# A change to a kernel

A Trainium2 kernel in Tile for eight cores. Each change is traced through the code before it is run; then its result is given, and at the end why.

## The inputs

From the reference program:

~~~python
kernel_name = 'mk_conv_preact_d2_conv_nchw32_r2_8fecf5'
~~~

The reference program's inputs, by name, type and shape, before any split over the cores:

~~~text
x: bfloat16 [8, 32, 192, 192]
L0_conv_w_off: bfloat16 [64, 32, 3, 3]
L0_conv_b_off: bfloat16 [64]
L0_conv_w_dcn: bfloat16 [32, 32, 3, 3]
L0_conv_b_dcn: bfloat16 [32]
L1_conv_w1: bfloat16 [32, 64]
L1_conv_b1: bfloat16 [64]
L1_conv_w2: bfloat16 [64, 288]
L1_conv_b2: bfloat16 [288]
~~~

## The kernel

This version passes the check below.

~~~python
import contextlib
import ml_dtypes
import numpy as np
from concourse import mybir
import concourse.bass as bass
from concourse.libnrt import PhysicalAddress, get_dma_mask_from_physical, logical_to_physical_core_id
BF = mybir.dt.bfloat16
F32 = mybir.dt.float32
A = mybir.AluOpType
AF = mybir.ActivationFunctionType
AX = mybir.AxisListType
BR = 25
W = 192
WP = 194
SHIFT = 92
CH = [(0, 5)] + [(5 + 4 * i, 4) for i in range(5)]
XG = [(2 * i, 2) for i in range(5)] + [(10, 1), (11, 1), (12, 1)]
ORDER = [5, 0, 1, 2, 3, 4]
SG = [(2 * i, 2) for i in range(10)] + [(20, 1), (21, 2), (23, 2)]
HW = W * W
def input_shard_spec():
    return {"x": (("core_a", "core_b"), None, None, None)}
def _const_tables():
    p = np.arange(128)
    ch = p % 32
    gm = (ch[:, None] // 2 == ch[None, :] // 2).astype(np.float32)
    cm = (ch[:, None] == ch[None, :]).astype(np.float32)
    ie = np.zeros((128, 2, 2, 2, 32), np.float32)
    for rt in range(2):
        for k in range(2):
            for c in range(32):
                for par in range(2):
                    ie[rt * 64 + k * 32 + c, par, k, par, c] = 1
    perm = np.zeros((128, 64), np.float32)
    for o in range(64):
        perm[o, (o % 2) * 32 + o // 2] = 1
    idn = np.zeros((128, 32), np.float32)
    for g in range(4):
        idn[g * 32:(g + 1) * 32] = np.eye(32)
    mk = np.zeros((128, 3, 2, 2, 32), np.float32)
    for rt in range(2):
        for pi in range(2):
            for c in range(32):
                for d in range(2):
                    for po in range(2):
                        rin = (-2 if d == 0 else 0) + pi
                        rout = -1 + po
                        kh = rin - rout + 1
                        if 0 <= kh < 3:
                            mk[rt * 64 + pi * 32 + c, kh, d, po, c] = 1
    cb = np.concatenate([a.reshape(128, -1) for a in (ie, perm, idn, mk)], axis=1).astype(ml_dtypes.bfloat16)
    cf = np.concatenate([gm, cm], axis=1)
    return cf, cb
def _core_tables():
    t = np.zeros((8, 128, 96), np.float32)
    p = np.arange(128)
    for pid in range(8):
        q = pid % 2
        pm = np.zeros((8, 2), np.float32)
        pm[(pid // 2) * 2:(pid // 2) * 2 + 2] = 1
        t[pid, :, 0:16] = pm.reshape(-1)
        m = np.zeros((128, 8, 2), np.float32)
        for pp in range(128):
            rt, par = pp // 64, (pp // 32) % 2
            for gi, (p0, n) in enumerate(XG):
                for k in range(2):
                    b = 2 * rt + k
                    own = []
                    for i in range(p0, p0 + n):
                        r = 2 * i + par
                        L = 25 * b + r
                        own.append(r < 25 and (L < 96 if q == 0 else L >= 4))
                    assert all(own) or not any(own)
                    m[pp, gi, k] = own[0]
        t[pid, :, 16:32] = m.reshape(128, 16)
        m = np.zeros((128, 13, 2), np.float32)
        mc = np.zeros((128, 13, 2), np.float32)
        for pp in range(128):
            b = pp // 32
            for gi, (r0, n) in enumerate(SG):
                own = [(25 * b + r < 96 if q == 0 else 25 * b + r >= 4) for r in range(r0, r0 + n)]
                assert all(own) or not any(own)
                m[pp, gi, :] = own[0]
                mc[pp, gi, :] = own[0] * n * 96
        t[pid, :, 32:58] = m.reshape(128, 26)
        t[pid, :, 58:84] = mc.reshape(128, 26)
    return t
def kernel(tc, ins, outs):
    nc = tc.nc
    x = ins["x"]
    out = outs[0]
    V, S, G, T = nc.vector, nc.scalar, nc.gpsimd, nc.tensor
    cf_np, cb_np = _const_tables()
    cf_d = nc.inline_tensor(cf_np, name="cf_tab")
    cb_d = nc.inline_tensor(cb_np, name="cb_tab")
    ct_d = nc.inline_tensor(_core_tables(), name="core_tab")
    NCB = cb_np.shape[1]
    land = nc.dram_tensor("land", [8, 32, W, W], BF)
    pid = nc.partition_id()
    R0 = (pid % 2) * SHIFT
    with contextlib.ExitStack() as es:
        const = es.enter_context(tc.tile_pool(name="const", bufs=1))
        big = es.enter_context(tc.tile_pool(name="big", bufs=1))
        big2 = es.enter_context(tc.tile_pool(name="big2", bufs=2))
        small = es.enter_context(tc.tile_pool(name="small", bufs=2))
        psO = es.enter_context(tc.tile_pool(name="psO", bufs=2, space=bass.MemoryType.PSUM))
        psS = es.enter_context(tc.tile_pool(name="psS", bufs=1, space=bass.MemoryType.PSUM))
        psC = es.enter_context(tc.tile_pool(name="psC", bufs=1, space=bass.MemoryType.PSUM))
        setup_cm = tc.tile_pool(name="setup", bufs=1)
        setup = setup_cm.__enter__()
        def psum_small():
            return psC.tile([128, 2, 512], F32, name="psc")
        xe_t = []
        def load_xe(w):
            xe = big2.tile([128, 27, W], BF, name="xe")
            xe_t.append(xe)
            for (lo, hi) in ((-1, 14), (14, 26)):
                for b in range(4):
                    a0, a1 = max(lo, 0 if b == 0 else lo), (min(hi, 25) if b == 3 else hi)
                    nc.sync.dma_start(out=xe[b * 32:(b + 1) * 32, a0 + 1:a1 + 1, :], in_=x[w][:, bass.ds(R0 + 25 * b + a0, a1 - a0), :])
        XC = {}
        for ci, (r0, n) in enumerate(CH):
            for w in range(2):
                if ci == 5 or w == 0:
                    XC[w, ci] = big.tile([128, 4, n, WP], BF, name="xc%d_%d" % (ci, w))
                else:
                    XC[w, ci] = XC[0, ci]
        def load_xw(w, ci):
            r0, n = CH[ci]
            t = XC[w, ci]
            for b in range(4):
                for d in range(3):
                    lo, hi = r0, r0 + n
                    if d == 0 and b == 0 and lo == 0:
                        lo = 1
                    if d == 2 and b == 3 and hi == 25:
                        hi = 24
                    nc.sync.dma_start(out=t[d * 32:(d + 1) * 32, b, lo - r0:hi - r0, 1:193],
                                      in_=x[w][:, bass.ds(R0 + 25 * b + lo + d - 1, hi - lo), :])
        load_xe(0)
        ct = const.tile([128, 96], F32, name="ct")
        nc.sync.dma_start(out=ct[:], in_=ct_d[bass.ds(nc.sync.partition_id(), 1)].rearrange("a p f -> (a p) f"))
        cf = const.tile([128, 256], F32, name="cf")
        nc.sync.dma_start(out=cf[:], in_=cf_d[:, :])
        cb = const.tile([128, NCB], BF, name="cb")
        nc.sync.dma_start(out=cb[:], in_=cb_d[:, :])
        wn_o = setup.tile([64, 288], BF, name="wn_o")
        nc.sync.dma_start(out=wn_o[:], in_=ins["L0_conv_w_off"].rearrange("o c a b -> o (c a b)"))
        wn_d = setup.tile([32, 288], BF, name="wn_d")
        nc.sync.dma_start(out=wn_d[:], in_=ins["L0_conv_w_dcn"].rearrange("o c a b -> o (c a b)"))
        load_xw(0, 5)
        bb = setup.tile([32, 12], BF, name="bb")
        nc.sync.dma_start(out=bb[:, 0:2], in_=ins["L0_conv_b_off"].rearrange("(c t) -> c t", t=2))
        nc.sync.dma_start(out=bb[:, 2:3], in_=ins["L0_conv_b_dcn"].rearrange("(c t) -> c t", t=1))
        nc.sync.dma_start(out=bb[:, 3:12], in_=ins["L1_conv_b2"].rearrange("(c t) -> c t", t=9))
        w1b = setup.tile([32, 64], BF, name="w1b")
        nc.sync.dma_start(out=w1b[:], in_=ins["L1_conv_w1"][:, :])
        w2b = setup.tile([64, 288], BF, name="w2b")
        nc.sync.dma_start(out=w2b[:], in_=ins["L1_conv_w2"][:, :])
        b1b = setup.tile([64, 1], BF, name="b1b")
        nc.sync.dma_start(out=b1b[:], in_=ins["L1_conv_b1"].rearrange("(p o) -> p o", o=1))
        load_xw(0, 0)
        load_xe(1)
        for ci in (1, 2, 3, 4):
            load_xw(0, ci)
        load_xw(1, 5)
        GM, CM = cf[:, 0:128], cf[:, 128:256]
        o = 0
        IE = cb[:, o:o + 256]; o += 256
        PERM = cb[0:64, o:o + 64]; o += 64
        IDN = cb[:, o:o + 32]; o += 32
        MK = cb[:, o:o + 384]; o += 384
        DXM = big.tile([128, 23, WP], BF, name="DXM")
        DXYM = big.tile([128, 22, WP], BF, name="DXYM")
        DYM = big.tile([128, 22, W], BF, name="DYM")
        D5 = [(big.tile([128, 6, WP], BF, name="DX5_%d" % w), big.tile([128, 5, WP], BF, name="DXY5_%d" % w),
               big.tile([128, 5, W], BF, name="DY5_%d" % w)) for w in range(2)]
        st_t = big.tile([128, 2, 14, WP], BF, name="S")
        x1_t = [big.tile([128, 2, 14, WP], BF, name="x1_%d" % w) for w in range(2)]
        ot = big.tile([128, 2, 2, 8, W], BF, name="ot")
        junk = big.tile([128, 9 * W], BF, name="junk")
        zt = const.tile([128, 200], BF, name="zt")
        b12 = const.tile([128, 12], F32, name="b12")
        b1f = const.tile([64, 1], F32, name="b1f")
        w1f = const.tile([32, 64], F32, name="w1f")
        w2f = const.tile([64, 9, 4, 32], BF, name="w2f")
        Wo0 = const.tile([96, 3, 64], BF, name="Wo0")
        Wd0 = const.tile([128, 2, 3, 64], BF, name="Wd0")
        msk = {"a": ct[:, 32:58].rearrange("p (g h) -> p g h", h=2), "ac": ct[:, 58:84].rearrange("p (g h) -> p g h", h=2)}
        M0, M5 = ct[:, 32:33], ct[:, 32 + 24:32 + 25]
        def act_sums(xe, a, i, r0, n):
            S.activation(out=junk[:, 0:n * W], in_=xe[:, r0 + 1:r0 + 1 + n, :].rearrange("p r w -> p (r w)"), func=AF.Identity, accum_out=a[:, 0, i:i + 1])
            S.activation(out=junk[:, 0:n * W], in_=xe[:, r0 + 1:r0 + 1 + n, :].rearrange("p r w -> p (r w)"), func=AF.Square, accum_out=a[:, 1, i:i + 1])
        MINE = []
        def stats_first(w):
            xe = xe_t[w]
            a = small.tile([128, 2, 4], F32, name="asum")
            mine = small.tile([128, 2], F32, name="mine")
            if w == 0:
                act_sums(xe, a, 0, 14, 7)
                act_sums(xe, a, 1, 21, 4)
                NG = 7
                st = small.tile([128, NG, 2, 3], F32, name="st")
                for gi, (r0, n) in enumerate(SG[:NG]):
                    V.bn_stats(st[:, gi, :, :].rearrange("p a b -> p (a b)"), xe[:, r0 + 1:r0 + 1 + n, :].rearrange("p r w -> p (r w)"))
                s1 = small.tile([128, 3, NG * 2], F32, name="s1")
                mk1, mkc = msk["a"][:, 0:NG], msk["ac"][:, 0:NG]
                sv = s1[:].rearrange("p a (g h) -> p a g h", h=2)
                V.tensor_tensor(out=sv[:, 0], in0=st[:, :, :, 1], in1=mkc, op=A.mult)
                V.tensor_tensor(out=sv[:, 1], in0=sv[:, 0], in1=st[:, :, :, 1], op=A.mult)
                V.tensor_tensor(out=sv[:, 2], in0=st[:, :, :, 2], in1=mk1, op=A.mult)
                V.tensor_tensor(out=s1[:, 1, :], in0=s1[:, 1, :], in1=s1[:, 2, :], op=A.add)
                V.tensor_reduce(out=mine[:], in_=s1[:, 0:2, :], axis=AX.X, op=A.add)
                V.tensor_tensor(out=mine[:], in0=mine[:], in1=a[:, :, 0], op=A.add)
                V.scalar_tensor_tensor(out=mine[:], in0=a[:, :, 1], scalar=M5, in1=mine[:], op0=A.mult, op1=A.add)
            else:
                for i, (r0, n) in enumerate(((0, 4), (4, 8), (12, 9), (21, 4))):
                    act_sums(xe, a, i, r0, n)
                    yield
                V.tensor_tensor(out=mine[:], in0=a[:, :, 1], in1=a[:, :, 2], op=A.add)
                V.scalar_tensor_tensor(out=mine[:], in0=a[:, :, 0], scalar=M0, in1=mine[:], op0=A.mult, op1=A.add)
                V.scalar_tensor_tensor(out=mine[:], in0=a[:, :, 3], scalar=M5, in1=mine[:], op0=A.mult, op1=A.add)
            MINE.append(mine)
        def edge_rows(w):
            xe = xe_t[w]
            S.copy(xe[0:32, 0, :], xe[0:32, 2, :])
            S.copy(xe[96:128, 26, :], xe[96:128, 24, :])
        def exchange(mine, nm):
            every = small.tile([128, 8, 2], F32, name="every" + nm, bufs=1)
            with tc.collective(replica_groups=[list(range(8))], shared_outs=[every[:]], sems=1) as cc:
                cc.remote_dma_broadcast_einops(every[:], mine[:], remote_sem=cc.sems[0], repeat="R p f -> S p R f")
                cc.wait_inc(cc.sems[0], 16, acquire=[every[:]])
            return every
        def total(every):
            tmp = small.tile([128, 8, 2], F32, name="ex_tmp")
            V.tensor_tensor(out=tmp[:], in0=every[:], in1=ct[:, 0:16].rearrange("p (r f) -> p r f", f=2), op=A.mult)
            tot = small.tile([128, 2], F32, name="ex_tot")
            V.tensor_reduce(out=tot[:], in_=tmp[:].rearrange("p r f -> p f r"), axis=AX.X, op=A.add)
            return tot
        I32 = mybir.dt.int32
        def moments(pg, n):
            me = small.tile([128, 2], F32, name="me")
            V.tensor_scalar(out=me[:], in0=pg, scalar1=1.0 / n, scalar2=None, op0=A.mult)
            nm2 = small.tile([128, 1], F32, name="nm2")
            V.scalar_tensor_tensor(out=nm2[:], in0=me[:, 0:1], scalar=me[:, 0:1], in1=me[:, 1:2], op0=A.mult, op1=A.subtract)
            var = small.tile([128, 1], F32, name="var")
            V.tensor_scalar(out=var[:], in0=nm2[:], scalar1=-1.0, scalar2=1e-5, op0=A.mult, op1=A.add)
            rstd = small.tile([128, 1], F32, name="rstd")
            V.tensor_scalar(out=rstd[:].bitcast(I32), in0=var[:].bitcast(I32), scalar1=1, scalar2=None, op0=A.logical_shift_right)
            V.tensor_scalar(out=rstd[:].bitcast(I32), in0=rstd[:].bitcast(I32), scalar1=-1, scalar2=0x5F3759DF, op0=A.mult, op1=A.add)
            nt = small.tile([128, 1], F32, name="nt")
            for _ in range(3):
                V.tensor_scalar(out=nt[:], in0=rstd[:], scalar1=var[:, 0:1], scalar2=rstd[:, 0:1], op0=A.mult, op1=A.mult)
                V.tensor_scalar(out=nt[:], in0=nt[:], scalar1=-0.5, scalar2=1.5, op0=A.mult, op1=A.add)
                V.tensor_scalar(out=rstd[:], in0=rstd[:], scalar1=nt[:, 0:1], scalar2=None, op0=A.mult)
            mb = small.tile([128, 1], BF, name="mb")
            S.copy(mb[:], me[:, 0:1])
            mf = small.tile([128, 1], F32, name="mf")
            S.copy(mf[:], mb[:])
            return me, rstd, mb, mf
        def fill(eng, dst, val, shape):
            p0, p1 = shape[0]
            f = shape[1]
            if f[0] == 2:
                src = zt[p0:p1, 0:f[1]]
            else:
                src = zt[p0:p1, 0:f[1] * f[2]].rearrange("p (a b) -> p a b", b=f[2])
            if eng is S:
                S.activation(out=dst, in_=src, func=AF.Identity, bias=val[p0:p1, 0:1], scale=1.0)
            else:
                eng.tensor_scalar(out=dst, in0=src, scalar1=val[p0:p1, 0:1], scalar2=None, op0=A.add)
        NORM = {}
        def fold_first(w, tot):
            pg = psum_small()
            T.matmul(pg[:, 0, 0:2], lhsT=GM, rhs=tot[:], start=True, stop=True)
            yield
            me, rstd, mb, mf = moments(pg[:, 0, 0:2], 2.0 * HW)
            Wo = small.tile([96, 3, 64], BF, name="Wo")
            V.tensor_scalar(out=Wo[:], in0=Wo0[:], scalar1=rstd[0:96, 0:1], scalar2=None, op0=A.mult)
            Wd = small.tile([128, 2, 3, 64], BF, name="Wd")
            V.tensor_scalar(out=Wd[:], in0=Wd0[:], scalar1=rstd[:, 0:1], scalar2=None, op0=A.mult)
            yield
            pb = psum_small()
            for b in range(4):
                for xy in range(2):
                    for kw in range(3):
                        T.matmul(pb[b * 32:(b + 1) * 32, 0, xy:xy + 1], lhsT=Wo[:, kw, xy * 32:(xy + 1) * 32], rhs=mb[0:96, :], start=kw == 0, stop=kw == 2)
            for rt in range(2):
                for i in range(6):
                    T.matmul(pb[rt * 64:(rt + 1) * 64, 1, 0:1], lhsT=Wd[0:64, i // 3, i % 3, :], rhs=mb[0:64, :], start=i == 0, stop=i == 5)
            yield
            bo = small.tile([128, 2], F32, name="bo")
            V.tensor_tensor(out=bo[:], in0=b12[:, 0:2], in1=pb[:, 0, 0:2], op=A.subtract)
            V.tensor_scalar(out=bo[:], in0=bo[:], scalar1=0.5, scalar2=None, op0=A.mult)
            bd = small.tile([128, 1], F32, name="bd")
            V.tensor_tensor(out=bd[:], in0=b12[:, 2:3], in1=pb[:, 1, 0:1], op=A.subtract)
            NORM[w] = (Wo, Wd, bo, bd, mf)
        def pads_x(w, ci):
            mf = NORM[w][4]
            r0, n = CH[ci]
            t = XC[w, ci]
            fill(G, t[0:96, :, :, 0:194:193].rearrange("p a b c -> p (a b) c"), mf, ((0, 96), (3, 4 * n, 2)))
            if ci == 0:
                fill(G, t[0:32, 0, 0, :], mf, ((0, 32), (2, WP)))
            if ci == 5:
                fill(G, t[64:96, 3, n - 1, :], mf, ((64, 96), (2, WP)))
        def pads_s(w):
            mf = NORM[w][4]
            fill(G, st_t[:, :, :, 0:194:193].rearrange("p a b c -> p (a b) c"), mf, ((0, 128), (3, 28, 2)))
        def dtiles(w, ci):
            if ci == 5:
                dx, dxy, dy = D5[w]
                return dx, dxy, dy, 20, 21
            return DXM, DXYM, DYM, -1, 0
        def diffs(w, ci, E):
            r0, n = CH[ci]
            dx, dxy, dy, bx, by = dtiles(w, ci)
            xe = xe_t[w]
            lo = {0: -1, 5: 20}.get(ci, r0 + 1)
            lo2 = {0: 0, 5: 21}.get(ci, r0 + 1)
            hi = r0 + n + 1
            E.tensor_tensor(out=dx[:, lo - bx:hi - bx, 2:193], in0=xe[:, lo + 1:hi + 1, 0:191], in1=xe[:, lo + 1:hi + 1, 1:192], op=A.subtract)
            E.tensor_scalar(out=dx[:, lo - bx:hi - bx, 1:194:192], in0=dx[:, lo - bx:hi - bx, 2:193:190], scalar1=-1.0, scalar2=None, op0=A.mult)
            E.tensor_tensor(out=dxy[:, lo2 - by:hi - by, 1:194], in0=dx[:, lo2 - 1 - bx:hi - 1 - bx, 1:194], in1=dx[:, lo2 - bx:hi - bx, 1:194], op=A.subtract)
            E.tensor_tensor(out=dy[:, lo2 - by:hi - by, :], in0=xe[:, lo2:hi, :], in1=xe[:, lo2 + 1:hi + 1, :], op=A.subtract)
        def offsets(w, ci):
            Wo, Wd, bo, bd, mf = NORM[w]
            r0, n = CH[ci]
            th = [chk.tile([128, 2, 5 * W], BF, name="P2", bufs=3), chk.tile([128, 2, 5 * W], BF, name="Y2", bufs=3)]
            t = XC[w, ci]
            for xy in range(2):
                for (a0, m) in ([(0, 4)] if n == 4 else [(0, 1), (1, 4)]):
                    po = psO.tile([128, 2, 512], F32, name="po")
                    for h0 in range(0, m, 2):
                        hn = min(2, m - h0)
                        for kw in range(3):
                            for b in range(4):
                                T.matmul(po[b * 32:(b + 1) * 32, h0 // 2, 0:hn * W], lhsT=Wo[:, kw, xy * 32:(xy + 1) * 32],
                                         rhs=t[0:96, b, a0 + h0:a0 + h0 + hn, kw:kw + W], start=kw == 0, stop=kw == 2)
                    o0 = a0 * W
                    if m == 1:
                        S.activation(out=th[xy][:, 0, o0:o0 + W], in_=po[:, 0, 0:W], func=AF.Tanh, bias=bo[:, xy:xy + 1], scale=0.5)
                    else:
                        S.activation(out=th[xy][:, 0, o0:o0 + 4 * W].rearrange("p (a b) -> p a b", a=2), in_=po[:, :, 0:2 * W], func=AF.Tanh, bias=bo[:, xy:xy + 1], scale=0.5)
            return th
        def v3(ap):
            return ap.rearrange("p (r w) -> p r w", w=W)
        def sample(w, ci, th):
            r0, n = CH[ci]
            N = n * W
            dx, dxy, dy, bx, by = dtiles(w, ci)
            rx, ry = r0 - bx, r0 - by
            P2, Y2 = th
            for D2 in th:
                V.tensor_scalar(out=D2[:, 1, 0:N], in0=D2[:, 0, 0:N], scalar1=0.5, scalar2=0.0, op0=A.mult, op1=A.min)
                V.tensor_scalar(out=D2[:, 0, 0:N], in0=D2[:, 0, 0:N], scalar1=0.5, scalar2=0.0, op0=A.mult, op1=A.max)
            g = chk.tile([128, 2, 2, 5 * W], BF, name="g", bufs=1)
            for rs in range(2):
                for s in range(2):
                    V.tensor_tensor(out=v3(g[:, rs, s, 0:N]), in0=v3(P2[:, s, 0:N]), in1=dxy[:, ry + rs:ry + rs + n, 1 + s:193 + s], op=A.mult)
            yield
            V.tensor_tensor(out=g[:, :, 0, 0:N], in0=g[:, :, 0, 0:N], in1=g[:, :, 1, 0:N], op=A.add)
            for rs in range(2):
                V.tensor_tensor(out=g[:, rs, 0, 0:N], in0=g[:, rs, 0, 0:N], in1=dy[:, ry + rs:ry + rs + n, :].rearrange("p r w -> p (r w)"), op=A.add)
            a = chk.tile([128, 2, 5 * W], BF, name="a", bufs=1)
            for s in range(2):
                V.tensor_tensor(out=v3(a[:, s, 0:N]), in0=v3(P2[:, s, 0:N]), in1=dx[:, rx:rx + n, 1 + s:193 + s], op=A.mult)
            b = chk.tile([128, 2, 5 * W], BF, name="b", bufs=1)
            V.tensor_tensor(out=b[:, :, 0:N], in0=g[:, :, 0, 0:N], in1=Y2[:, :, 0:N], op=A.mult)
            yield a, b
        def gather(w, ci, a, b):
            xe = xe_t[w]
            r0, n = CH[ci]
            groups = [(r0, 0, 2 * ci + 1)] if ci else [(-1, -1, 0), (1, 1, 1)]
            for (ro, l0, pr) in groups:
                ps = psS.tile([128, 2, 512], F32, name="pss")
                single = ro < 0
                cols = W if single else 2 * W
                terms = [None, a[:, 0], a[:, 1], b[:, 0], b[:, 1]]
                pars = (0,) if single else (0, 1)
                seq = [(t, par) for t in terms for par in pars]
                for si, (t, par) in enumerate(seq):
                    for rt in range(2):
                        sl = slice(rt * 64, (rt + 1) * 64)
                        lr = l0 + (1 - par)
                        if t is None:
                            gr = ro + (1 - par) + 1
                            rhs = xe[sl, gr:gr + (1 if single else 3):(1 if single else 2), :]
                        else:
                            rhs = t[sl, :].rearrange("p (r w) -> p r w", w=W)[:, lr:lr + (1 if single else 3):(1 if single else 2), :]
                        T.matmul(ps[:, rt, 0:cols], lhsT=IE[sl, par * 128:(par + 1) * 128], rhs=rhs, start=si == 0, stop=si == len(seq) - 1)
                if single:
                    S.copy(st_t[:, :, 0, 1:193], ps[:, :, 0:W])
                else:
                    S.copy(st_t[:, :, pr:pr + 2, 1:193], ps[:, :, 0:2 * W].rearrange("p a (r w) -> p a r w", w=W))
        def halos(w):
            mf = NORM[w][4]
            cp = S.copy
            cp(st_t[32:64, :, 13, 1:193], st_t[64:96, :, 0, 1:193])
            cp(st_t[96:128, 0, 13, 1:193], st_t[0:32, 1, 0, 1:193])
            cp(st_t[0:32, :, 13, 1:193], st_t[96:128, :, 1, 1:193])
            cp(st_t[64:96, 0, 13, 1:193], st_t[32:64, 1, 1, 1:193])
            fill(S, st_t[64:128, 1, 13, :], mf, ((64, 128), (2, WP)))
            cp(st_t[96:128, :, 0, 1:193], st_t[0:32, :, 12, 1:193])
            cp(st_t[32:64, 1, 0, 1:193], st_t[64:96, 0, 12, 1:193])
            fill(S, st_t[32:64, 0, 0, :], mf, ((32, 64), (2, WP)))
        ACC = {}
        def conv2(w, gi):
            Wo, Wd, bo, bd, mf = NORM[w]
            x1 = x1_t[w]
            acc = ACC[w]
            p0, n = XG[gi]
            pc = psC.tile([128, 2, 512], F32, name="psc")
            t = XC[w, min(p0 // 2, 5)]
            q0 = CH[min(p0 // 2, 5)][0]
            for par in ((1, 0) if p0 == 12 else (0,)):
                for k in (1, 0):
                    for rt in range(2):
                        b = 2 * rt + k
                        if p0 < 12:
                            for pr in range(2):
                                sl = 2 * p0 + pr + 1 - q0
                                T.matmul(pc[rt * 64 + pr * 32:rt * 64 + pr * 32 + 32, k, 0:n * W], lhsT=IDN[0:32, :], rhs=t[0:32, b, sl:sl + 2 * n - 1:2, 1:193], start=True, stop=False)
                        else:
                            g = 32 + 32 * par
                            T.matmul(pc[rt * 64 + par * 32:rt * 64 + par * 32 + 32, k, 0:W], lhsT=IDN[g:g + 32, :], rhs=t[g:g + 32, b, 24 - q0, 1:193], start=True, stop=False)
            for d in range(2):
                for kw in range(3):
                    for k in range(2):
                        for rt in range(2):
                            T.matmul(pc[rt * 64:(rt + 1) * 64, k, 0:n * W], lhsT=Wd[k * 64:(k + 1) * 64, d, kw, :],
                                     rhs=st_t[k * 64:(k + 1) * 64, rt, p0 + d:p0 + d + n, kw:kw + W], start=False, stop=d == 1 and kw == 2)
            for ks in ([slice(0, 2)] if 1 <= gi <= 4 else [slice(0, 1), slice(1, 2)]):
                nk, k = ks.stop - ks.start, ks.start
                S.activation(out=x1[:, ks, p0 + 1:p0 + 1 + n, 1:193], in_=pc[:, ks, 0:n * W].rearrange("p k (r w) -> p k r w", w=W), func=AF.Identity, bias=bd[:, 0:1], scale=1.0, accum_out=acc[:, 0, gi, k:k + 1])
                S.activation(out=junk[:, 0:nk * n * W].rearrange("p (k f) -> p k f", k=nk), in_=pc[:, ks, 0:n * W], func=AF.Square, bias=bd[:, 0:1], scale=1.0, accum_out=acc[:, 1, gi, k:k + 1])
        AFTER = {5: [6], 0: [0, 7], 1: [1], 2: [2], 3: [3], 4: [4, 5]}
        KER = {}
        CC = []
        every_b = const.tile([128, 8, 2], F32, name="every_b")
        def dynamic(w):
            x1, acc = x1_t[w], ACC[w]
            m2 = small.tile([128, 2, 16], F32, name="m2")
            V.tensor_tensor(out=m2[:], in0=acc[:].rearrange("p s g k -> p s (g k)"), in1=ct[:, None, 16:32].broadcast_to([128, 2, 16]), op=A.mult)
            mine2 = small.tile([128, 2], F32, name="mine2")
            V.tensor_reduce(out=mine2[:], in_=m2[:], axis=AX.X, op=A.add)
            if w == 0:
                every = exchange(mine2, "b0")
            else:
                every = every_b
                CC[0].remote_dma_broadcast_einops(every[:], mine2[:], remote_sem=CC[0].sems[4], repeat="R p f -> S p R f")
                CC[0].wait_inc(CC[0].sems[4], 16, acquire=[every[:]])
            S.copy(x1[32:64, 1, 0, 1:193], x1[0:32, 0, 13, 1:193])
            S.copy(x1[96:128, 1, 0, 1:193], x1[64:96, 0, 13, 1:193])
            S.copy(x1[96:128, 0, 0, 1:193], x1[0:32, 1, 13, 1:193])
            yield
            tot = total(every)
            pg = psum_small()
            T.matmul(pg[:, 0, 0:2], lhsT=GM, rhs=tot[:], start=True, stop=True)
            T.matmul(pg[:, 0, 2:3], lhsT=CM, rhs=tot[:, 0:1], start=True, stop=True)
            yield
            chm = small.tile([128, 1], F32, name="chm")
            V.tensor_scalar(out=chm[:], in0=pg[:, 0, 2:3], scalar1=1.0 / HW, scalar2=None, op0=A.mult)
            me, rstd, mb, mf = moments(pg[:, 0, 0:2], 2.0 * HW)
            pooled = small.tile([128, 1], F32, name="pooled")
            V.tensor_scalar(out=pooled[:], in0=chm[:], scalar1=me[:, 0:1], scalar2=rstd[:, 0:1], op0=A.subtract, op1=A.mult)
            ph = psum_small()
            T.matmul(ph[0:64, 0, 0:1], lhsT=w1f[:], rhs=pooled[0:32, :], start=True, stop=True)
            fill(S, x1[:, :, :, 0:194:193].rearrange("p a b c -> p (a b) c"), mf, ((0, 128), (3, 28, 2)))
            fill(S, x1[32:64, 0, 0, :], mf, ((32, 64), (2, WP)))
            fill(S, x1[96:128, 1, 13, :], mf, ((96, 128), (2, WP)))
            yield
            hdn = small.tile([64, 1], BF, name="hdn")
            V.tensor_scalar(out=hdn[:], in0=ph[0:64, 0, 0:1], scalar1=b1f[:, 0:1], scalar2=0.0, op0=A.add, op1=A.max)
            pk = psum_small()
            for t in range(9):
                T.matmul(pk[:, 0, t:t + 1], lhsT=w2f[:, t, :, :].rearrange("h g c -> h (g c)"), rhs=hdn[:], start=True, stop=True)
            yield
            ks = small.tile([128, 9], F32, name="ks")
            V.tensor_tensor(out=ks[:], in0=pk[:, 0, 0:9], in1=b12[:, 3:12], op=A.add)
            V.tensor_scalar(out=ks[:], in0=ks[:], scalar1=rstd[:, 0:1], scalar2=None, op0=A.mult)
            ksum = small.tile([128, 1], F32, name="ksum")
            V.tensor_reduce(out=ksum[:], in_=ks[:], axis=AX.X, op=A.add)
            bw = small.tile([128, 1], F32, name="bw")
            V.tensor_scalar(out=bw[:], in0=ksum[:], scalar1=mf[:, 0:1], scalar2=-1.0, op0=A.mult, op1=A.mult)
            V.tensor_scalar(out=ks[:, 4:5], in0=ks[:, 4:5], scalar1=1.0, scalar2=None, op0=A.add)
            Ww = small.tile([128, 2, 3, 64], BF, name="Ww")
            MK3 = MK.rearrange("p (h d o) -> p h d o", h=3, d=2)
            tw = small.tile([128, 2, 64], F32, name="tw")
            for kw in range(3):
                V.tensor_scalar(out=tw[:], in0=MK3[:, 0], scalar1=ks[:, kw:kw + 1], scalar2=None, op0=A.mult)
                V.scalar_tensor_tensor(out=tw[:], in0=MK3[:, 1], scalar=ks[:, 3 + kw:4 + kw], in1=tw[:], op0=A.mult, op1=A.add)
                V.scalar_tensor_tensor(out=Ww[:, :, kw, :], in0=MK3[:, 2], scalar=ks[:, 6 + kw:7 + kw], in1=tw[:], op0=A.mult, op1=A.add)
            KER[w] = (Ww, bw)
        def depthwise(w, k, i0, eng):
            Ww, bw = KER[w]
            x1 = x1_t[w]
            for po in range(2):
                pc = psO.tile([128, 2, 512], F32, name="po")
                for d in range(2):
                    for kw in range(3):
                        for t in range(4):
                            for rt in range(2):
                                j = 3 * t + i0 + d
                                T.matmul(pc[t * 32:(t + 1) * 32, rt, 0:2 * W], lhsT=Ww[rt * 64:(rt + 1) * 64, d, kw, po * 32:(po + 1) * 32],
                                         rhs=x1[rt * 64:(rt + 1) * 64, k, j:j + 2, kw:kw + W], start=d == 0 and kw == 0, stop=d == 1 and kw == 2)
                ov = ot[:, k, :, 2 * i0 + po:2 * i0 + po + 3:2, :]
                iv = pc[:, :, 0:2 * W].rearrange("p a (r w) -> p a r w", w=W)
                if eng is S or po == 0:
                    S.activation(out=ov, in_=iv, func=AF.Identity, bias=bw[:, 0:1], scale=1.0)
                else:
                    V.tensor_scalar(out=ov, in0=iv, scalar1=bw[:, 0:1], scalar2=None, op0=A.add)
        def pieces(q, k):
            res = []
            for rt in range(2):
                b = 2 * rt + k
                for t in range(4):
                    lo, hi = 6 * t, 6 * t + (7 if t == 3 else 6)
                    if q == 0 and b == 3:
                        hi = min(hi, 21)
                    if q == 1 and b == 0:
                        lo = max(lo, 4)
                    if lo < hi:
                        res.append((b, t * 32, rt, lo, hi - lo, lo + 1 - 6 * t))
            return res
        def dst_of(base, img, q, pc):
            b, p0, rt, lo, n, sl = pc
            r = SHIFT * q + 25 * b + lo
            return base[img][:, r:r + n, :].rearrange("c r w -> c (r w)")
        def src_of(pc):
            b, p0, rt, lo, n, sl = pc
            return ot[p0:p0 + 32, b % 2, rt, sl:sl + n, :].rearrange("p r w -> p (r w)")
        def send(w, k):
            cc = CC[0]
            for arm in tc.SwitchCoreId([mybir.EngineType.Pool, mybir.EngineType.SP], n=128):
                rank = arm.logical % 8
                if rank != 0:
                    dp = logical_to_physical_core_id(arm.logical - rank, arm.node_id_4, trn_type="TRN2")
                    pa = PhysicalAddress.from_phys(dp, node_id=arm.node_id_4)
                    mask = get_dma_mask_from_physical(arm.pa.phys, dp)
                    for pcx in pieces(rank % 2, k):
                        cc.remote_dma(dst_of(land, 2 * (rank // 2) + w, rank % 2, pcx), src_of(pcx), remote_sem=cc.sems[2 * w + k], pid=pa.pnc, routing_id=pa.rid, dma_engine_mask=mask)
                else:
                    cc.wait_entry_barrier(synchronizes=[land[:]])
                    for pcx in pieces(0, k):
                        nc.sync.dma_start(out=dst_of(out, w, 0, pcx), in_=src_of(pcx))
        def store(w, k):
            cc = CC[0]
            for arm in tc.SwitchCoreId([mybir.EngineType.Pool, mybir.EngineType.SP], n=128):
                rank = arm.logical % 8
                if rank == 0:
                    tot_inc = 0
                    for r in range(1, 8):
                        sp = logical_to_physical_core_id(arm.logical + r, arm.node_id_4, trn_type="TRN2")
                        tot_inc += bin(get_dma_mask_from_physical(sp, arm.pa.phys)).count("1") * len(pieces(r % 2, k))
                    cc.wait_inc(cc.sems[2 * w + k], tot_inc, acquire=[land[:]])
                    for r in range(1, 8):
                        im, q = 2 * (r // 2) + w, r % 2
                        for b in (k, 2 + k):
                            lo, hi = (4 if q == 1 and b == 0 else 0), (21 if q == 0 and b == 3 else 25)
                            r0 = SHIFT * q + 25 * b
                            nc.sync.dma_start(out=out[im][:, r0 + lo:r0 + hi, :], in_=land[im][:, r0 + lo:r0 + hi, :])
        ET = mybir.EngineType
        with tc.manual_schedule(engines={ET.PE, ET.Activation, ET.DVE, ET.Pool}):
            V.memset(zt[:], 0.0)
            S.activation(out=junk[:, 0:8], in_=zt[:, 0:8], func=AF.Tanh)
            G.memset(Wd0[:], 0.0)
            for _ in stats_first(0):
                pass
            mine = MINE[0]
            edge_rows(0)
            every = exchange(mine, "a0")
            for w in range(2):
                ACC[w] = small.tile([128, 2, 8, 2], F32, name="acc")
                G.memset(ACC[w][:], 0.0)
                G.memset(x1_t[w][0:32, :, 0, :], 0.0)
                G.memset(x1_t[w][64:96, :, 0, :], 0.0)
            diffs(0, 5, V)
            b12b = setup.tile([32, 12], F32, name="b12b")
            G.tensor_copy(b12b[:], bb[:])
            G.tensor_copy(b1f[:], b1b[:])
            G.tensor_copy(w1f[:], w1b[:])
            for g in range(4):
                G.tensor_copy(w2f[:, :, g, :], w2b[:].rearrange("h (c t) -> h t c", t=9))
            won = setup.tile([64, 9, 32], BF, name="won")
            S.copy(won[:], wn_o[:].rearrange("o (c t) -> o t c", t=9))
            wdn = setup.tile([32, 9, 4, 32], BF, name="wdn")
            for g in range(4):
                S.copy(wdn[:, :, g, :], wn_d[:].rearrange("o (c t) -> o t c", t=9))
            pw = psO.tile([128, 2, 512], F32, name="po")
            for kh in range(3):
                for kw in range(3):
                    T.matmul(pw[kh * 32:(kh + 1) * 32, 0, kw * 64:(kw + 1) * 64], lhsT=won[:, kh * 3 + kw, :], rhs=PERM, start=True, stop=True)
            S.copy(Wo0[:], pw[0:96, 0, 0:192].rearrange("p (k o) -> p k o", k=3))
            pw2 = psO.tile([128, 2, 512], F32, name="po")
            for t in range(9):
                T.matmul(pw2[:, 0, t * 32:(t + 1) * 32], lhsT=wdn[:, t, :, :].rearrange("o g c -> o (g c)"), rhs=IDN[0:32, :], start=True, stop=True)
            WT = pw2[:, 0, 0:288].rearrange("p (a b o) -> p a b o", a=3, b=3)
            for g in range(4):
                for (pin, d, po, kh) in ((0, 0, 0, 1), (0, 0, 1, 0), (1, 0, 0, 0), (0, 1, 1, 2), (1, 1, 0, 2), (1, 1, 1, 1)):
                    if pin == g % 2:
                        S.copy(Wd0[g * 32:(g + 1) * 32, d, :, po * 32:(po + 1) * 32], WT[g * 32:(g + 1) * 32, kh, :, :])
            pbb = psO.tile([128, 2, 512], F32, name="po")
            T.matmul(pbb[:, 0, 0:12], lhsT=CM[0:32, :], rhs=b12b[:], start=True, stop=True)
            S.copy(b12[:], pbb[:, 0, 0:12])
            setup_cm.__exit__(None, None, None)
            chk = es.enter_context(tc.tile_pool(name="chk", bufs=2))
            diffs(0, 0, G)
            tot = total(every)
            for _ in fold_first(0, tot):
                pass
            pads_x(0, 5)
            pads_x(0, 0)
            pads_s(0)
            for ci in (1, 2, 3, 4):
                diffs(0, ci, G)
                pads_x(0, ci)
            steps = [(w, ci) for w in range(2) for ci in ORDER]
            ths = {}
            for st_ in steps[:2]:
                ths[st_] = offsets(*st_)
            def norm_b():
                yield from stats_first(1)
                every = exchange(MINE[1], "a1")
                diffs(1, 5, G)
                yield
                tot = total(every)
                for _ in fold_first(1, tot):
                    pass
                pads_x(1, 5)
            def tail_a():
                d = dynamic(0)
                next(d)
                yield
                next(d)
                next(d)
                yield
                next(d)
                yield
                for _ in d:
                    pass
                yield
                es.enter_context(open_cc())
                depthwise(0, 0, 0, S)
                yield
                depthwise(0, 0, 2, S)
                send(0, 0)
                yield
                depthwise(0, 1, 0, S)
                yield
                depthwise(0, 1, 2, S)
                send(0, 1)
                yield
                store(0, 0)
                store(0, 1)
            @contextlib.contextmanager
            def open_cc():
                with tc.collective(replica_groups=[list(range(8))], shared_outs=[land[:], every_b[:]], sems=5) as cc:
                    CC.append(cc)
                    yield
            side, pend = [], []
            def slot():
                for g in list(side):
                    try:
                        next(g)
                        break
                    except StopIteration:
                        side.remove(g)
            for i, (w, ci) in enumerate(steps):
                if i == 1:
                    side.append(norm_b())
                    edge_rows(1)
                if i == 6:
                    pads_s(1)
                sm = sample(w, ci, ths[w, ci])
                next(sm)
                slot()
                if i + 2 < len(steps):
                    nw, nci = steps[i + 2]
                    ths[nw, nci] = offsets(nw, nci)
                if i >= 1:
                    pw_, pci = steps[i - 1]
                    for gi in AFTER[pci]:
                        conv2(pw_, gi)
                    if pw_ == 0 and pci != 5:
                        load_xw(1, pci)
                a, b = next(sm)
                gather(w, ci, a, b)
                if 2 <= i <= 6:
                    diffs(1, ORDER[i - 1], G)
                    if i > 2:
                        pend.append(ORDER[i - 2])
                if i == 7:
                    pend.append(4)
                if ci == 0:
                    halos(w)
                if i == 6:
                    side.append(tail_a())
                slot()
                while pend and 1 in NORM:
                    pads_x(1, pend.pop(0))
            for gi in AFTER[steps[-1][1]]:
                conv2(1, gi)
            for g in side:
                for _ in g:
                    pass
            for _ in dynamic(1):
                pass
            for k in range(2):
                depthwise(1, k, 0, V)
                depthwise(1, k, 2, V)
                send(1, k)
            for k in range(2):
                store(1, k)
~~~

## The check

Each version is built for the chip and then run in the instruction-level simulator with its race detector on. The run must end, and the outputs must be finite and agree with the reference within bounds. A version can fail by a data race, a semaphore race, a deadlock, NaN or inf, wrong values, a read of memory that it has not written, or a refusal by the build. The simulator fills memory that was never written with NaN and refuses most reads of bytes that still belong to an earlier tile. Tile gives a tile its slot at its first write; tiles of one tag take their slots in the order in which the code first writes them, while other ready work may be reordered; a deadlock over slots is found when the kernel is built.

## Change 1, to the kernel above

~~~diff
--- before.py
+++ after.py
@@ -194,7 +194,7 @@
         MINE = []
         def stats_first(w):
             xe = xe_t[w]
-            a = small.tile([128, 2, 4], F32, name="asum")
+            a = small.tile([128, 2, 5], F32, name="asum")
             mine = small.tile([128, 2], F32, name="mine")
             if w == 0:
                 act_sums(xe, a, 0, 14, 7)
@@ -214,12 +214,13 @@
                 V.tensor_tensor(out=mine[:], in0=mine[:], in1=a[:, :, 0], op=A.add)
                 V.scalar_tensor_tensor(out=mine[:], in0=a[:, :, 1], scalar=M5, in1=mine[:], op0=A.mult, op1=A.add)
             else:
-                for i, (r0, n) in enumerate(((0, 4), (4, 8), (12, 9), (21, 4))):
+                for i, (r0, n) in enumerate(((0, 4), (21, 4), (4, 6), (10, 6), (16, 5))):
                     act_sums(xe, a, i, r0, n)
                     yield
-                V.tensor_tensor(out=mine[:], in0=a[:, :, 1], in1=a[:, :, 2], op=A.add)
+                yield
+                V.tensor_reduce(out=mine[:], in_=a[:, :, 2:5], axis=AX.X, op=A.add)
                 V.scalar_tensor_tensor(out=mine[:], in0=a[:, :, 0], scalar=M0, in1=mine[:], op0=A.mult, op1=A.add)
-                V.scalar_tensor_tensor(out=mine[:], in0=a[:, :, 3], scalar=M5, in1=mine[:], op0=A.mult, op1=A.add)
+                V.scalar_tensor_tensor(out=mine[:], in0=a[:, :, 1], scalar=M5, in1=mine[:], op0=A.mult, op1=A.add)
             MINE.append(mine)
         def edge_rows(w):
             xe = xe_t[w]
@@ -295,15 +296,15 @@
             bd = small.tile([128, 1], F32, name="bd")
             V.tensor_tensor(out=bd[:], in0=b12[:, 2:3], in1=pb[:, 1, 0:1], op=A.subtract)
             NORM[w] = (Wo, Wd, bo, bd, mf)
-        def pads_x(w, ci):
+        def pads_x(w, ci, E=G):
             mf = NORM[w][4]
             r0, n = CH[ci]
             t = XC[w, ci]
-            fill(G, t[0:96, :, :, 0:194:193].rearrange("p a b c -> p (a b) c"), mf, ((0, 96), (3, 4 * n, 2)))
+            fill(E, t[0:96, :, :, 0:194:193].rearrange("p a b c -> p (a b) c"), mf, ((0, 96), (3, 4 * n, 2)))
             if ci == 0:
-                fill(G, t[0:32, 0, 0, :], mf, ((0, 32), (2, WP)))
+                fill(E, t[0:32, 0, 0, :], mf, ((0, 32), (2, WP)))
             if ci == 5:
-                fill(G, t[64:96, 3, n - 1, :], mf, ((64, 96), (2, WP)))
+                fill(E, t[64:96, 3, n - 1, :], mf, ((64, 96), (2, WP)))
         def pads_s(w):
             mf = NORM[w][4]
             fill(G, st_t[:, :, :, 0:194:193].rearrange("p a b c -> p (a b) c"), mf, ((0, 128), (3, 28, 2)))
@@ -405,12 +406,12 @@
             cp(st_t[32:64, 1, 0, 1:193], st_t[64:96, 0, 12, 1:193])
             fill(S, st_t[32:64, 0, 0, :], mf, ((32, 64), (2, WP)))
         ACC = {}
-        def conv2(w, gi):
+        def conv2(w, gi, pool=None):
             Wo, Wd, bo, bd, mf = NORM[w]
             x1 = x1_t[w]
             acc = ACC[w]
             p0, n = XG[gi]
-            pc = psC.tile([128, 2, 512], F32, name="psc")
+            pc = psC.tile([128, 2, 512], F32, name="psc") if pool is None else psO.tile([128, 2, 512], F32, name="po")
             t = XC[w, min(p0 // 2, 5)]
             q0 = CH[min(p0 // 2, 5)][0]
             for par in ((1, 0) if p0 == 12 else (0,)):
@@ -576,12 +577,8 @@
                 G.memset(x1_t[w][0:32, :, 0, :], 0.0)
                 G.memset(x1_t[w][64:96, :, 0, :], 0.0)
             diffs(0, 5, V)
+            diffs(0, 0, V)
             b12b = setup.tile([32, 12], F32, name="b12b")
-            G.tensor_copy(b12b[:], bb[:])
-            G.tensor_copy(b1f[:], b1b[:])
-            G.tensor_copy(w1f[:], w1b[:])
-            for g in range(4):
-                G.tensor_copy(w2f[:, :, g, :], w2b[:].rearrange("h (c t) -> h t c", t=9))
             won = setup.tile([64, 9, 32], BF, name="won")
             S.copy(won[:], wn_o[:].rearrange("o (c t) -> o t c", t=9))
             wdn = setup.tile([32, 9, 4, 32], BF, name="wdn")
@@ -600,21 +597,30 @@
                 for (pin, d, po, kh) in ((0, 0, 0, 1), (0, 0, 1, 0), (1, 0, 0, 0), (0, 1, 1, 2), (1, 1, 0, 2), (1, 1, 1, 1)):
                     if pin == g % 2:
                         S.copy(Wd0[g * 32:(g + 1) * 32, d, :, po * 32:(po + 1) * 32], WT[g * 32:(g + 1) * 32, kh, :, :])
+            S.copy(b12b[:], bb[:])
+            S.copy(b1f[:], b1b[:])
+            S.copy(w1f[:], w1b[:])
+            tot = total(every)
+            ff = fold_first(0, tot)
+            next(ff)
             pbb = psO.tile([128, 2, 512], F32, name="po")
             T.matmul(pbb[:, 0, 0:12], lhsT=CM[0:32, :], rhs=b12b[:], start=True, stop=True)
             S.copy(b12[:], pbb[:, 0, 0:12])
+            for _ in ff:
+                pass
+            pads_x(0, 5, S)
+            pads_x(0, 0, S)
+            for g in range(4):
+                G.tensor_copy(w2f[:, :, g, :], w2b[:].rearrange("h (c t) -> h t c", t=9))
             setup_cm.__exit__(None, None, None)
             chk = es.enter_context(tc.tile_pool(name="chk", bufs=2))
-            diffs(0, 0, G)
-            tot = total(every)
-            for _ in fold_first(0, tot):
-                pass
-            pads_x(0, 5)
-            pads_x(0, 0)
+            diffs(0, 1, G)
+            pads_x(0, 1)
             pads_s(0)
-            for ci in (1, 2, 3, 4):
+            for ci in (2, 3, 4):
                 diffs(0, ci, G)
                 pads_x(0, ci)
+            diffs(1, 5, G)
             steps = [(w, ci) for w in range(2) for ci in ORDER]
             ths = {}
             for st_ in steps[:2]:
@@ -622,23 +628,14 @@
             def norm_b():
                 yield from stats_first(1)
                 every = exchange(MINE[1], "a1")
-                diffs(1, 5, G)
                 yield
                 tot = total(every)
                 for _ in fold_first(1, tot):
                     pass
                 pads_x(1, 5)
             def tail_a():
-                d = dynamic(0)
-                next(d)
-                yield
-                next(d)
-                next(d)
-                yield
-                next(d)
-                yield
-                for _ in d:
-                    pass
+                for _ in dynamic(0):
+                    yield
                 yield
                 es.enter_context(open_cc())
                 depthwise(0, 0, 0, S)
@@ -667,8 +664,9 @@
                     except StopIteration:
                         side.remove(g)
             for i, (w, ci) in enumerate(steps):
+                if i == 0:
+                    side.append(norm_b())
                 if i == 1:
-                    side.append(norm_b())
                     edge_rows(1)
                 if i == 6:
                     pads_s(1)
@@ -680,7 +678,7 @@
                     ths[nw, nci] = offsets(nw, nci)
                 if i >= 1:
                     pw_, pci = steps[i - 1]
-                    for gi in AFTER[pci]:
+                    for gi in AFTER[pci] if i != 6 else []:
                         conv2(pw_, gi)
                     if pw_ == 0 and pci != 5:
                         load_xw(1, pci)
@@ -694,13 +692,16 @@
                     pend.append(4)
                 if ci == 0:
                     halos(w)
+                if i == 5:
+                    for gi in AFTER[ci]:
+                        conv2(w, gi, psO)
                 if i == 6:
                     side.append(tail_a())
                 slot()
                 while pend and 1 in NORM:
                     pads_x(1, pend.pop(0))
             for gi in AFTER[steps[-1][1]]:
-                conv2(1, gi)
+                conv2(1, gi, psO)
             for g in side:
                 for _ in g:
                     pass
~~~

### Trace

**1. Hunks, in order.**
- `asum` grows to `[128, 2, 5]`.
- `stats_first(1)` uses five row groups, adds a bare `yield`, and reduces slices 2:5.
- `pads_x` takes an engine argument.
- `conv2` may take its PSUM from tag `po` instead of `psc`.
- `diffs(0, 0)` moves from Pool to Vector, ahead of the weight preparation.
- The copies of `b12b`, `b1f` and `w1f` move to Scalar, and the `w2f` copies move later. `fold_first(0)` starts before `pbb`, and the w=0 pads for 5 and 0 go to Scalar.
- `diffs(1, 5, G)` leaves `norm_b` and goes before `steps`.
- `tail_a` yields at each yield of `dynamic(0)`.
- `norm_b` is appended at i == 0. `edge_rows(1)` stays at i == 1.
- conv2 after step 5 moves into i == 5 with `po`. The last conv2 calls also use `po`.

**2. Statistics for w=1.** Do the groups still cover rows 0 to 24 once? (0,4), (21,4), (4,6), (10,6), (16,5) give 0-3, 21-24, 4-9, 10-15 and 16-20: all 25 rows, once each. Slot 0 takes `M0`, the mask of the first group. Slot 1 takes `M5`, the mask of rows 23-24, which the core tables give the same value as 21-22, since 75+21 = 96 is the limit. `a[:, :, 2:5]` reduced on X gives `[128, 2]`, which fits `mine`. `junk` holds 9*W and the largest group is 6 rows. For w=0 only slots 0 and 1 are written and read. The arithmetic holds.

**3. Scalar pads.** Is `fill(S, ...)` well formed? The branch `if eng is S:` uses an Identity activation with `bias=val[p0:p1, 0:1]`. For ci=5 the source is `zt[0:96, 0:32]` viewed as 16 by 2; for ci=0 it is 20 by 2; the single rows use 194 of the 200 columns. `zt` is zeroed by the first memset. `mf` is in `NORM[0]`, set when `for _ in ff` finishes, before `pads_x(0, 5, S)`. The columns 0 and 193 are not targets of `load_xw`, which writes `1:193`. This closes.

**4. Setup reordering.** Who reads `b12` first? `bo` in the last part of `fold_first`, run by `for _ in ff` after `S.copy(b12[:], pbb[:, 0, 0:12])`. `next(ff)` issues only the `GM` matmul into `psc`. `Wo0` and `Wd0` are filled by Scalar before `moments` and the scaling. The matmul `pbb` reads `b12b`, copied on Scalar just above. `w2b`, `bb`, `b1b` and `w1b` are all read before `setup_cm.__exit__`. `pw`, `pw2` and `pbb` rotate through the two `po` slots, and each reader is issued ahead of the next reuse. No missing producer here.

**5. `diffs(0, 0, V)`.** It reads `xe_t[0]`. For ci=0, lo = -1, hi = 6, so xe rows 0 to 6 are read. Row 0 of partitions 0:32 comes from `edge_rows(0)`, which is issued before the first exchange and so before this call. Written first.

**6. `diffs(1, 5, G)` in its new place.** The same question has to be put to w=1: who writes every row of `xe_t[1]` that it reads, before it runs? For ci=5, r0 = 21 and n = 4, so `lo` = 20, `hi` = 26, `bx` = 20. The first operation is

`E.tensor_tensor(out=dx[:, lo - bx:hi - bx, 2:193], in0=xe[:, lo + 1:hi + 1, 0:191], ...)`

It reads xe rows 21 to 26 on all 128 partitions. The last operation reads `xe[:, lo2 + 1:hi + 1, :]`, rows 22 to 26. Row 26 is included in both.

**7. Writers of row 26.** `load_xe(1)` handles (14, 26) as its second piece. For b = 0, 1, 2, a1 = 26, so the destination is `xe[..., 15:27, :]`, row 26 included. For b = 3, `(min(hi, 25) if b == 3 else hi)` gives 25, so the destination is `xe[96:128, 15:26, :]`, and row 26 is left out. The only other writer is `S.copy(xe[96:128, 26, :], xe[96:128, 24, :])` in `edge_rows`. For w=1 that is called under `if i == 1:` in the step loop.

**8. Order of the two.** Before the change, `side.append(norm_b())` and `edge_rows(1)` stood together at i == 1, and `diffs(1, 5, G)` was reached inside the generator only after the statistics yields, hence after the copy. Now `diffs(1, 5, G)` is traced before `steps` is even built, with `edge_rows(1)` one full iteration later. Tile takes dependencies from the traced accesses, so the later copy becomes a write that must follow the Pool read. No schedule can put the copy first.

Could other data already lie there? `xe` has tag `xe` in `big2` with two buffers and exactly two tiles are made, so w=1 takes a fresh slot and no earlier tile of that tag filled it. Partitions 96-127 of row 26, 192 bf16 each, are therefore unwritten when Pool reads them.

**9. Does it matter to the result?** If the read is let through, the subtraction puts the fill NaN into row 5 of `DX5_1` and row 4 of `DXY5_1` and `DY5_1`. `sample(1, 5, ...)` reads `dxy` rows 0 to 4 (`ry + rs` with ry = 0, n = 4) and `dy` alike. On odd cores, b = 3 row 24 is an owned output row, so nothing masks it. No later `diffs(1, 5, ...)` rewrites these tiles.

**10. Remaining places: conv2 on `po`.** At i == 5, `AFTER[4]` is [4, 5]. gi 4 reads `st_t` rows 8 to 10, gi 5 reads 10 and 11. `gather(0, 4)` has just written 9 and 10, ci=5 wrote 11 and 12, ci=3 wrote 7 and 8. At i == 6 the list is empty, so nothing is done twice, and `load_xw(1, 4)` comes after the reads. The two-bank shape is the same in both tags.

**11. `tail_a`.** `pg` is now held across a slot, where it was not before. Can a `psc` conv2 block on it for ever? The reader `moments` is a Vector instruction in the next slot. Ahead of it on Vector stand `sample` parts whose offsets were issued two steps earlier and whose `a`, `b` slots wait on the previous gather, already ahead on TensorE. The wait ends. `ph` and `pk` follow the same pattern. No cycle.

**12. `norm_b` at i == 0.** It reads only xe rows 1 to 25 for its sums, which the loads write, so its own early start is harmless.

**13. Weighing.** The one fault found is certain on every schedule: Pool reads `xe_t[1][96:128, 26, :]` before its only writer. It arises early, before any w=1 sampling. NaN further on would be its consequence, so the forecast is a read of never-written memory, with NaN as the alternative label for the same event.

Verdict before the run: it reads memory that it has not written, or goes out of bounds (chance of passing: 3 in 100).

### Result

The version read memory that it had not written, or went out of bounds.

~~~text
concourse.bass_interp.WorkerFailure: Worker process crashed during simulation: 1 (exit code 1), 2 (exit code 1), 3 (exit code 1), 4 (exit code 1), 5 (exit code 1), 6 (exit code 1), 7 (exit code 1), 8 (exit code 1)
Worker 1 raised RuntimeError: Attempt to read data for sbuf tensor xe_187 (id: 23) accessed memory that's partially uninitialized
(The other workers' errors are in this exception's `raised`, and on stderr.)
~~~

## Trying a fix

Steps 6 to 8 found this fault. The partially uninitialized sbuf tensor `xe_187` (id 23) is very likely `xe_t[1]`: the message gives neither partition nor row. `edge_rows(1)` must precede the early `diffs(1, 5, G)`, which can keep its new place.

~~~diff
--- before.py
+++ after.py
@@ -621,4 +621,5 @@
                 diffs(0, ci, G)
                 pads_x(0, ci)
+            edge_rows(1)
             diffs(1, 5, G)
             steps = [(w, ci) for w in range(2) for ci in ORDER]
@@ -667,6 +668,4 @@
                 if i == 0:
                     side.append(norm_b())
-                if i == 1:
-                    edge_rows(1)
                 if i == 6:
                     pads_s(1)
~~~

The copy on Scalar now writes `xe[96:128, 26, :]` before Pool reads it, and its source row 24 comes from `load_xe(1)`, issued long before. No buffer or PSUM slot is added. The later differences still find both edge rows written. What remains is a second fault hidden by the first, but a pass is likely. Chance of passing: 88 in 100.

The patched version passed the check.

The run confirms the cure: the mirror row has its writer before the Pool read, and the outputs pass; the patched version was not run on a chip. `diffs(1, 5, G)` keeps its early place, so every hunk of the change stays. What it gives up is the later place of the two Scalar copies, which now stand ahead of the first `offsets`. The other hunks passed only together, so none is proven alone.

## Why change 1 failed

The rule comes from the check's text: a version can fail by a read of memory that it has not written. Tile takes dependencies in traced order, so a writer traced after the read cannot supply it.

In the passing kernel `diffs(1, 5, G)` sat in `norm_b` after the yields of `stats_first(1)`, so `edge_rows(1)` had been issued first.

A chip would be harmed (not run): on odd cores, stale bytes enter `DY5_1` row 4 and reach image row 92 + 75 + 24 = 191, an owned row.

The trace in hindsight. No error in the trace bears on this result. Steps 6 to 8 decided it, and they hold.

The failure itself settles the early read and, since it came in the simulator after the build, that there is no deadlock over slots, which was step 11's question. The patched version keeps the `po` use in conv2, the yields of `dynamic(0)`, the Scalar pads and the setup reordering, so the doubts of steps 3, 4 and 10 are settled for the simulator by that pass. Step 11's argument that the wait ends was the least fully traced. No second fault showed.

To carry over. When a read is hoisted, list every writer of the bytes that it reads, on every partition, and see that each is traced before it, including small mirror copies left behind at the old place. The bulk loads may cover all partitions but one block.
